# A change to a kernel

A Trainium2 kernel in raw Bass. Each change is traced through the code before it is run; then its result is given, and at the end why.

## The inputs

From the reference program:

~~~python
kernel_name = 'mk_conv_seq_d2_conv_nchw96_679cf8'
~~~

The reference program's inputs, by name, type and shape:

~~~text
x: float32 [32, 96, 56, 56]
L0_conv_conv_w: float32 [96, 1, 7, 7]
L0_conv_conv_b: float32 [96]
L0_conv_ln_g: float32 [96]
L0_conv_ln_b: float32 [96]
L0_conv_w1: float32 [96, 384]
L0_conv_b1: float32 [384]
L0_conv_w2: float32 [384, 96]
L0_conv_b2: float32 [96]
L0_conv_layer_scale: float32 [96, 1, 1]
L1_conv_conv_w: float32 [96, 1, 5, 5]
L1_conv_conv_b: float32 [96]
L1_conv_x_proj_w: float32 [14, 96]
L1_conv_dt_w: float32 [96, 6]
L1_conv_dt_b: float32 [96]
L1_conv_A_logs: float32 [96, 4]
L1_conv_Ds: float32 [96]
~~~

## The kernel

This version passes the check below. Parts that the changes do not touch are left out, as marked.

~~~python
from contextlib import ExitStack
import numpy as np
import concourse.bass as bass
from concourse import mybir
F32 = mybir.dt.float32
F32R = mybir.dt.float32r
ALU = mybir.AluOpType
ACT = mybir.ActivationFunctionType
AX_X = mybir.AxisListType.X
ds = bass.ds
IMAGES, C, H, W = 32, 96, 56, 56
L = H * W
GI = 4
GROUPS = IMAGES // GI
ROWS = 2
TOK = ROWS * W
IMG_BLK = H // ROWS
BLOCKS = GI * IMG_BLK
BLKS = 4
BT = BLKS * TOK
BANDS = L // BT
UNITS = GI * BANDS
BANK = 512
CQ = 4
QUNITS = C // CQ
TW = 4
K1, PAD1 = 7, 3
COLS1 = W + 2 * PAD1
WIN1 = ROWS * COLS1
KT1 = (ROWS + K1 - 1) // ROWS
NWIN1 = (H + 2 * PAD1) // ROWS
TURNS1 = -(-NWIN1 // TW)
SLOTS1 = 6
FF = 4 * C
FT = FF // 128
FS = 2
LN_EPS = 1e-5
CHUNK = 7
CHUNKS = BLOCKS // CHUNK
HELD = 2
K2, PAD2 = 5, 2
COLS2 = W + 2 * PAD2
WIN2 = ROWS * COLS2
KT2 = (ROWS + K2 - 1) // ROWS
NWIN2 = (H + 2 * PAD2) // ROWS
CB = 32
CBS = C // CB
TURNS2 = 2
TW2 = NWIN2 // TURNS2
SLOTS2 = 3
HALVES = 2
SLABS = 3
AHEAD = 5
ZSTEPS = 3
U_SLOTS = 3
U_AHEAD = U_SLOTS
H_SLOTS = 6
Y_LAG = 2
Z_SLOTS = 2
DA_SLOTS = 7
DA_LEAD = 5
Y_SLOTS = 2
N, R = 4, 6
EPS = 1e-9
LOG_EPS = float(np.log(np.float32(EPS)))
TILES = GI * C // 128
STEPS = TILES * N
DT0 = 2 * N * GI
ONE = DT0 + GI * R
XD = ONE + 1
assert (BANDS * STEPS) % DA_SLOTS == 0 and (BANDS * STEPS) % H_SLOTS == 0
assert TILES == CBS and GI * CB == 128
def window_copy(win, ps_stage, n):
    i, part = n // TURNS1, n % TURNS1
    a, z = part * TW, min((part + 1) * TW, NWIN1)
    return (win[:, :, i, a:z].rearrange("p c w -> p w c"),
            ps_stage[n % 2][0:WIN1, 0:(z - a) * C].rearrange("p (w c) -> p w c", c=C))
def layer0(nc, groups, x, t1, consts, x1):
    xrow = x.rearrange("b c h w -> (b c) (h w)")
    ximg = x.rearrange("b c h w -> (b c) h w")
    with ExitStack() as ctx:
        def sb(name, shape, dt=F32):
            return ctx.enter_context(nc.sbuf_tensor(name, shape, dt))
        def pb(name):
            return ctx.enter_context(nc.psum_tensor(name, [128, BANK], F32))
        def sem(name):
            return ctx.enter_context(nc.semaphore(name))
        ident = sb("ident1", [128, 128])
        w1 = sb("w1", [C, FF])
        w1_part = [sb(f"w1_{part}", [C, FF], F32R) for part in ("high", "low")]
        w2 = sb("w2", [128, FT, C])
        w2_part = [sb(f"w2_{part}", [128, FS, C], F32R) for part in ("high", "low")]
        b1 = sb("b1", [128, FT])
        b2 = sb("b2", [C, 1])
        gain = sb("gain", [C, 1])
        shift = sb("shift", [C, 1])
        scale_col = sb("scale_col", [C, 1])
        scale_row = sb("scale_row", [128, C])
        bias_row = sb("bias_row", [TOK, C])
        xpad = sb("xpad", [C, H + 2 * PAD1, COLS1])
        win = sb("win", [WIN1, C, GI, NWIN1])
        taps = [sb(f"taps1_{i}", [128, CQ, KT1, TOK]) for i in range(SLOTS1)]
        conv = sb("conv1", [TOK, BLOCKS, C])
# ... lines 104 to 167 left out
        def staged(k):
            return conv[0:C, :, :].rearrange("p b c -> p (b c)")[:, (k - 1) * L:k * L]
        BORDERS = 4
        TURNS = GI * TURNS1
        TURN = {BANDS * (i - 1) + 3 + k: i * TURNS1 + 2 * k for i in range(1, GI) for k in range(TURNS1 // 2)}
        PREPARED = 5
        last = groups - 1
        HELD_UNITS = range(UNITS - HELD, UNITS)
        @block.sync
        def _(sp):
            c = consts
            loads = [(ident[:, :], c["ident"]), (w1[:, :], c["w1"]),
                     (w2[:, :, :], c["w2"].rearrange("(t p) c -> p t c", p=128)),
                     (b1[:, :], c["b1"]),
# ... lines 182 to 187 left out
            def load_image(f, i):
                sp.dma_start(xpad[:, PAD1:PAD1 + H, PAD1:PAD1 + W],
                             ximg[ds((f * GI + i) * C, C), :, :]).then_inc(xpad_ready, 16)
            def load_taps(q):
                slot = q % SLOTS1
                sp.dma_start(taps[slot][:, :, :, :], t1[q]).then_inc(taps_ready[slot], 16)
            def load_xres(f, u):
                sp.dma_start(xres[u % 2][:, :],
                             xrow[ds((f * GI + u // BANDS) * C, C), (u % BANDS) * BT:(u % BANDS + 1) * BT]
                             ).then_inc(xres_ready[u % 2], 16)
            sp.dma_start(*loads[0]).then_inc(ident_in, 16)
            sp.wait_ge(xpad_zero, BORDERS)
            load_image(0, 0)
            for k in range(1, GI):
                sp.dma_start(staged(k), xrow[k * C:(k + 1) * C, :]).then_inc(staged_in, 16)
            load_taps(0)
            for dst, src in loads[1:]:
                sp.dma_start(dst, src).then_inc(consts_in, 16)
            for q in range(1, SLOTS1):
                load_taps(q)
            load_xres(0, 0)
            load_xres(0, 1)
            def next_image(f):
                sp.wait_ge(win_turned, f * TURNS)
                load_image(f, 0)
            def conv_taps(g, more):
                for q in range(QUNITS):
                    if more or q + SLOTS1 < QUNITS:
                        sp.wait_ge(conv_done, g * QUNITS + q + 1)
                        load_taps((q + SLOTS1) % QUNITS)
            def unit(g, u, more):
                if more and (u == 0 or u % BANDS == BANDS - 1) and (u + 1) // BANDS + 1 < GI:
                    i = (u + 1) // BANDS + 1
                    sp.wait_ge(win_turned, (g + 1) * TURNS + TURNS1 * i)
                    load_image(g + 1, i)
                sp.wait_ge(x1_done, g * UNITS + u + 1)
                sp.dma_start(x1[ds((g * GI + u // BANDS) * C, C), (u % BANDS) * BT:(u % BANDS + 1) * BT],
                             x1o[u % 2][:, :]).then_inc(x1_stored[u % 2], 16)
                if u + 2 < UNITS:
                    load_xres(g, u + 2)
                elif more:
                    load_xres(g + 1, u + 2 - UNITS)
            def group(g, after):
                for u in range(UNITS - HELD):
                    unit(g, u, True)
                if after:
                    next_image(g + 2)
                conv_taps(g + 1, after)
                for u in HELD_UNITS:
                    unit(g, u, True)
            assert last > 1
            next_image(1)
# ... lines 240 to 243 left out
            for u in range(UNITS):
                unit(last, u, False)
            for p in range(2):
                sp.wait_ge(x1_stored[p], 16 * (groups * UNITS // 2 + 1))
        @block.gpsimd
        def _(pool):
# ... lines 250 to 253 left out
            def rstd(g, c):
                pool.wait_ge(ln_var_ready, g * CHUNKS + c + 1)
                nc.gpsimd.tensor_tensor(ln_rstd[c % 2][:, :], ln_var[c % 2][:, :], minus_half[:, :],
                                        ALU.pow).then_inc(rstd_ready, 1)
            def h_low_part(g, u):
                for t in range(FS):
                    pool.wait_ge(h_high_ready, (g * UNITS + u) * FS + t + 1)
                    nc.gpsimd.tensor_tensor(h_low[u % 2][:, t, :], act_h[u % 2][:, t, :], h_high[u % 2][:, t, :],
                                            ALU.subtract).then_inc(h_low_ready[t], 1)
            def unit(g, u):
                h_low_part(g, u)
                for c, step in ln_at[u]:
                    if step == 4:
                        rstd(g, c)
            def group(g):
                for u in range(UNITS - HELD):
                    unit(g, u)
                for c, u in enumerate(HELD_UNITS):
                    unit(g, u)
                    rstd(g + 1, c)
            rstd(0, 0)
# ... lines 275 to 277 left out
            for u in range(UNITS):
                unit(last, u)
        @block.vector
        def _(dve):
# ... lines 282 to 302 left out
            def keep_windows(f, n):
                dve.wait_ge(win_turned, f * TURNS + n + 1)
                nc.vector.tensor_copy(*window_copy(win, ps_stage, n)).then_inc(win_kept_dve, 1)
            def channel_sums(g, k):
                dve.wait_ge(conv_kept, g * QUNITS + 2 * k + 2)
                nc.vector.tensor_reduce(ln_part[:, :, k], conv[:, :, 2 * k * CQ:(2 * k + 2) * CQ], AX_X,
                                        ALU.add).then_inc(ln_part_ready, 1)
            def ln(g, c, step):
# ... lines 311 to 328 left out
                elif step == 4:
                    dve.wait_ge(ln_ss_ready, n)
                    nc.vector.tensor_scalar(ln_var[k][:, :], ln_ss[k][:, :], 1.0 / C, LN_EPS, ALU.mult,
                                            ALU.add).then_inc(ln_var_ready, 1)
                else:
                    dve.wait_ge(rstd_ready, n)
                    nc.vector.tensor_tensor(blocks, blocks, ln_rstd[k][:, :].unsqueeze(2).broadcast_to(wide),
                                            ALU.mult).then_inc(ln_scaled, 1)
            def normed(g, u):
                dve.wait_ge(hn_high_ready, g * UNITS + u + 1)
                nc.vector.tensor_tensor(hn_low[u % 2][:, :], ps_back[0:C, 0:BT], hn_high[u % 2][:, :],
                                        ALU.subtract).then_inc(hn_ready, 1)
            def residual(g, u):
                dve.wait_ge(down_done, g * UNITS + u + 1)
                dve.wait_ge(xres_ready[u % 2], (g * (UNITS // 2) + u // 2 + 1) * 16)
                dve.wait_ge(x1_stored[u % 2], (g * (UNITS // 2) + u // 2 + 1) * 16)
                nc.vector.scalar_tensor_tensor(x1o[u % 2][:, :], ps_down[u % 2][0:C, 0:BT], b2[:, 0:1],
                                               xres[u % 2][:, :], ALU.add, ALU.add).then_inc(x1_done, 1)
            def keep_conv(g):
                for q in range(QUNITS):
                    dve.wait_ge(conv_done, g * QUNITS + q + 1)
                    nc.vector.tensor_tensor(
                        conv[:, :, q * CQ:(q + 1) * CQ].rearrange("p b c -> p c b"),
                        ps_stage[q % 2][0:TOK, 0:CQ * BLOCKS].rearrange("p (c b) -> p c b", c=CQ),
                        bias_row[:, q * CQ:(q + 1) * CQ].unsqueeze(2).broadcast_to([TOK, CQ, BLOCKS]),
                        ALU.add).then_inc(conv_kept, 1)
                    if q > 0 and q % 2 == 0:
                        channel_sums(g, q // 2 - 1)
                channel_sums(g, QUNITS // 2 - 1)
                dve.wait_ge(ln_part_ready, (g + 1) * (QUNITS // 2))
            def begin(g, more, held):
                a, b = HELD_UNITS
                for c, step in ((0, 0), (0, 1), (1, 0), (0, 2), (1, 1), (0, 3), (0, 4), ("windows", 0),
# ... lines 362 to 371 left out
                    elif more:
                        keep_windows(g + 1, step)
            def unit(g, u, more):
                if u + 1 < UNITS:
                    normed(g, u + 1)
# ... lines 377 to 386 left out
            def group(g, after):
                for u in range(UNITS - HELD):
                    unit(g, u, True)
                normed(g, UNITS - 1)
                residual(g, UNITS - HELD - 1)
                keep_conv(g + 1)
                begin(g + 1, after, True)
# ... lines 394 to 411 left out
        def _(act):
            def keep_windows(f, n):
                act.wait_ge(win_turned, f * TURNS + n + 1)
                nc.scalar.activation(*window_copy(win, ps_stage, n), ACT.Copy).then_inc(win_kept_act, 1)
            def square(g, c):
                act.wait_ge(ln_centred, g * CHUNKS + c + 1)
                nc.scalar.activation(sq[c % 2][:, :, :], conv[:, c * CHUNK:(c + 1) * CHUNK, :],
                                     ACT.Square).then_inc(sq_ready, 1)
            def hn_high_part(g, u):
                act.wait_ge(back_done, g * UNITS + u + 1)
                nc.scalar.activation(hn_high[u % 2][:, :], ps_back[0:C, 0:BT],
                                     ACT.Copy).then_inc(hn_high_ready, 1)
            def gelu(g, u):
                if u >= 2:
                    act.wait_ge(down_done, g * UNITS + u - 1)
                for t in range(FT):
                    act.wait_ge(up_done, (g * UNITS + u) * FT + t + 1)
                    nc.scalar.activation(act_h[u % 2][:, t, :], ps_up[t][:, 0:BT], ACT.Gelu,
                                         bias=b1[:, t:t + 1]).then_inc(gelu_done, 1)
            def h_high_part(g, u, t):
                act.wait_ge(gelu_done, (g * UNITS + u) * FT + t + 1)
                nc.scalar.activation(h_high[u % 2][:, t, :], act_h[u % 2][:, t, :], ACT.Copy).then_inc(h_high_ready, 1)
            def begin(g, more, held):
# ... lines 435 to 456 left out
                if more:
                    keep_windows(g + 1, 5)
            def unit(g, u, more):
                gelu(g, u)
                if more and u == 0:
# ... lines 462 to 471 left out
            def group(g, after):
                for u in range(UNITS - HELD):
                    unit(g, u, True)
                hn_high_part(g, UNITS - 1)
                begin(g + 1, after, True)
# ... lines 477 to 487 left out
        def _(pe):
            def turn_windows(f, first, n):
# ... lines 490 to 497 left out
                for j, w in enumerate(range(part * TW, min((part + 1) * TW, NWIN1))):
                    mm = nc.tensor.transpose(ps_stage[n % 2][0:WIN1, j * C:(j + 1) * C],
                                             pixels[:, w * WIN1:(w + 1) * WIN1], ident[0:C, 0:C])
                mm.then_inc(win_turned, 1)
            def convolve(g):
                pe.wait_ge(win_kept_dve, (g + 1) * (TURNS // 2))
                pe.wait_ge(win_kept_act, (g + 1) * (TURNS // 2))
                for q in range(QUNITS):
# ... lines 506 to 508 left out
                    for c in range(CQ):
                        for k in range(KT1):
                            mm = nc.tensor.matmul(
                                ps_stage[q % 2][0:TOK, c * BLOCKS:(c + 1) * BLOCKS],
                                taps[q % SLOTS1][0:WIN1, c, k, :],
# ... lines 514 to 516 left out
            def back(g, u):
                pe.wait_ge(ln_scaled, g * CHUNKS + (u * BLKS + BLKS - 1) // CHUNK + 1)
                if u >= 1:
                    pe.wait_ge(hn_ready, g * UNITS + u)
                for j in range(BLKS):
                    mm = nc.tensor.transpose(ps_back[0:C, j * TOK:(j + 1) * TOK],
                                             conv[:, u * BLKS + j, :], ident[0:TOK, 0:TOK])
                mm.then_inc(back_done, 1)
            def up(g, u):
                pe.wait_ge(hn_ready, g * UNITS + u + 1)
                for t in range(FT):
                    if u > 0:
                        pe.wait_ge(gelu_done, (g * UNITS + u - 1) * FT + t + 1)
                    cols = slice(t * 128, (t + 1) * 128)
                    nc.tensor.matmul(ps_up[t][:, 0:BT], w1_part[0][:, cols], hn_high[u % 2][:, :],
                                     start=True, stop=False)
                    nc.tensor.matmul(ps_up[t][:, 0:BT], w1_part[1][:, cols], hn_high[u % 2][:, :],
                                     start=False, stop=False)
                    nc.tensor.matmul(ps_up[t][:, 0:BT], w1_part[0][:, cols], hn_low[u % 2][:, :],
                                     start=False, stop=True).then_inc(up_done, 1)
            def down(g, u):
                total = ps_down[u % 2][0:C, 0:BT]
                if u >= 2:
                    pe.wait_ge(x1_done, g * UNITS + u - 1)
                for t in range(FS):
                    pe.wait_ge(h_high_ready, (g * UNITS + u) * FS + t + 1)
                    for part in range(2):
                        nc.tensor.matmul(total, w2_part[part][:, t, :], h_high[u % 2][:, t, :],
                                         start=(t == 0 and part == 0), stop=False)
                for t in range(FS, FT):
                    pe.wait_ge(gelu_done, (g * UNITS + u) * FT + t + 1)
                    nc.tensor.matmul(total, w2[:, t, :], act_h[u % 2][:, t, :], start=False, stop=False)
                for t in range(FS):
                    pe.wait_ge(h_low_ready[t], g * UNITS + u + 1)
                    mm = nc.tensor.matmul(total, w2_part[0][:, t, :], h_low[u % 2][:, t, :],
                                          start=False, stop=(t == FS - 1))
                mm.then_inc(down_done, 1)
            def begin(g, more, held):
# ... lines 555 to 569 left out
                if more:
                    for n in (4, 5):
                        turn_windows(g + 1, False, n)
            def unit(g, u, more):
                up(g, u)
                if more and u == 0:
                    for n in (6, 7):
                        turn_windows(g + 1, False, n)
                if u + 1 < UNITS:
                    back(g, u + 1)
                if more and u in TURN:
                    turn_windows(g + 1, False, TURN[u])
                    turn_windows(g + 1, False, TURN[u] + 1)
                if u > 0:
                    down(g, u - 1)
            def group(g, after):
                for u in range(UNITS - HELD):
                    unit(g, u, True)
                back(g, UNITS - 1)
                down(g, UNITS - HELD - 1)
                convolve(g + 1)
                begin(g + 1, after, True)
# ... lines 592 to 595 left out
            for t in range(FT):
                mm = nc.tensor.matmul(ps_down[0][:, t:t + 1], w1[:, t * 128:(t + 1) * 128], shift[:, 0:1],
                                      start=True, stop=True)
            mm.then_inc(shift_done, 1)
# ... lines 600 to 605 left out
            for u in range(UNITS):
                unit(last, u, False)
            down(last, UNITS - 1)
def layer1(nc, groups, x1, t2, consts, out):
    x1img = x1.rearrange("r (h w) -> r h w", h=H)
    bc = nc.dram_tensor("bc_dram", (BANDS, N, 2, GI, BT), F32, kind="Internal").ap()
    with ExitStack() as ctx:
        def sb(name, shape, dt=F32):
            return ctx.enter_context(nc.sbuf_tensor(name, shape, dt))
        def pb(name):
            return ctx.enter_context(nc.psum_tensor(name, [128, BANK], F32))
        def sem(name):
            return ctx.enter_context(nc.semaphore(name))
# ... lines 619 to 621 left out
        one_rows = sb("one_rows", [XD, 1])
        skip = sb("skip", [128, TILES, 128])
        ds_col = sb("ds_col", [128, TILES])
        conv_bias = sb("conv_bias", [128, TILES])
# ... lines 626 to 630 left out
        win = [sb(f"win2_{i}", [WIN2, CB, GI, NWIN2]) for i in range(2)]
        taps = [sb(f"taps2_{i}", [128, CQ, KT2, TOK]) for i in range(SLOTS2)]
        conv = sb("conv2", [TOK, IMG_BLK, GI * C])
        xs = sb("xs", [128, TILES, L])
        xd = sb("xd", [XD, BT])
        z_log = [sb(f"z_log{i}", [128, BT]) for i in range(Z_SLOTS)]
# ... lines 637 to 644 left out
        h_last = sb("h_last", [128, STEPS])
        y = [sb(f"y{i}", [128, BT]) for i in range(Y_SLOTS)]
        ps_front = [pb(f"ps_front{i}") for i in range(2)]
        ps_prep = [pb(f"ps_prep{i}") for i in range(2)]
        ps_q = [pb(f"ps_q{i}") for i in range(2)]
        ps_y = [pb(f"ps_y{i}") for i in range(Y_SLOTS)]
        no_q = ps_q[0][:, BT:BT + 1]
        consts_in = sem("consts2_in")
        prepared = sem("prepared2")
        slab_ready = [sem(f"slab_ready{i}") for i in range(SLABS)]
        taps_ready = [sem(f"taps2_ready{i}") for i in range(SLOTS2)]
        front_done = sem("front_done")
        front_kept = sem("front_kept")
# ... lines 658 to 678 left out
        y_added = sem("y_added")
        y_kept = sem("y_kept")
        y_stored = [sem(f"y_stored{i}") for i in range(Y_SLOTS)]
        block = ctx.enter_context(nc.Block())
        last = groups - 1
        CONSTS = 16 * 6
        BORDERS = 4
        PREPARED = 4 + TILES + 1
        S = BANDS * STEPS
        RUNS = BANDS * TILES
        KEPT = (BANDS - 1) * STEPS
        CONVS = CB // CQ
        turns = [[("turn", cb, i, p) for i in range(GI) for p in range(TURNS2)] for cb in range(CBS)]
        assert len(turns[0]) == CONVS
        units, schedule, backs = [], [[] for _ in range(S)], [[] for _ in range(S)]
        def place(step, unit):
            for piece in range(HALVES if unit[0] == "conv" else 1):
                schedule[step + piece].append((len(units), piece))
            units.append(unit)
        def place_backs(step, runs):
            for t, b in runs:
                backs[step].append(len(units))
                units.append(("back", t, b, 0))
        for k in range(CONVS):
            place(k, turns[0][k])
        for cb in range(CBS):
            for k in range(CONVS):
                if cb + 1 < CBS:
                    step = CONVS + (cb * CONVS + k) * (HALVES + 1)
                else:
                    step = CONVS + cb * CONVS * (HALVES + 1) + k * HALVES
                if step == 3 * STEPS - 1 + (STEPS - 1) % 2 - 1:
                    place_backs(step, [(0, b) for b in range(3)])
# ... lines 712 to 714 left out
                if cb + 1 < CBS:
                    place(step + HALVES, turns[cb + 1][k])
        place_backs(6 * STEPS, [(2, b) for b in range(6)] + [(0, 5), (1, 5)])
        EARLY = len(units)
        place_backs(0, [(t, BANDS - 1) for t in range(TILES)])
        FRONT = len(units)
        assert FRONT == CBS * (GI * TURNS2 + CONVS) + RUNS and max(len(pieces) for pieces in schedule) == 1
        bank = [ps_front[(i + (i >= EARLY)) % 2] for i in range(FRONT)]
        unit_step = [None] * FRONT
        for step in range(S):
            for i, piece in schedule[step]:
                if piece == 0:
                    unit_step[i] = step
        kept_at = [[] for _ in range(S)]
        for step in range(S):
            for i, piece in schedule[step]:
                if units[i][0] == "turn" or piece == HALVES - 1:
                    kept_at[step + 1].append(i)
        turn_unit = [units.index(("turn", k // GI, k % GI, TURNS2 - 1)) for k in range(CBS * GI)]
        conv_unit = [units.index(("conv", k // CONVS, k % CONVS, 0)) for k in range(QUNITS)]
        back_unit = {(t, b): units.index(("back", t, b, 0)) for t in range(TILES) for b in range(BANDS)}
        PROJECT_AT = (0, 0, 1)
        XD_AT = 2
        STORE_XD_AT = 3
        DELTA_AT = (3, 5, 7)
        Z_AT = (4, 6, 8)
        SUM_AT = (7, 9, 11)
        DXS_AT, DXS_NOW = (8, 10), 1
        LOAD_B_AT, LOAD_C_AT, LOAD_C_NOW = (6, 7, 8, 9), (10, 11), {0: 2, 1: 3}
        def z_bank(t):
            return ps_prep[(1 + t) % 2]
        def y_uses(g, r):
            k = r % Y_SLOTS
            return g * len(range(k, RUNS, Y_SLOTS)) + r // Y_SLOTS
        def next_band(g, b):
            return (g, b + 1) if b + 1 < BANDS else (g + 1, 0)
        @block.sync
        def _(sp):
            sp.dma_start(ident[:, :], consts["ident"]).then_inc(ident_in, 16)
            small = [(xproj[:, :, :], consts["xproj"]),
# ... lines 755 to 758 left out
                     (a_neg[:, :, :], consts["a_logs"])]
            def load_slab(f, first, k):
                if k >= SLABS:
                    sp.wait_ge(front_done, f * FRONT + turn_unit[k - SLABS] + 1)
                elif not first:
                    sp.wait_ge(front_done, (f - 1) * FRONT + turn_unit[k - SLABS] + 1)
                rows = slice(CB * (k % SLABS), CB * (k % SLABS) + CB)
                sp.dma_start(xpad[rows, PAD2:PAD2 + H, PAD2:PAD2 + W],
                             x1img[ds((f * GI + k % GI) * C + CB * (k // GI), CB), :, :]
                             ).then_inc(slab_ready[k % SLABS], 16)
            def load_taps(f, first, k):
                if k >= SLOTS2:
                    sp.wait_ge(front_done, f * FRONT + conv_unit[k - SLOTS2] + 1)
                elif not first:
                    sp.wait_ge(front_done, (f - 1) * FRONT + conv_unit[k - SLOTS2] + 1)
                sp.dma_start(taps[k % SLOTS2][:, :, :, :], t2[k]).then_inc(taps_ready[k % SLOTS2], 16)
            loads = [(load_slab, k, turn_unit[k] - TURNS2 + 1) for k in range(CBS * GI)]
            loads += [(load_taps, k, conv_unit[k]) for k in range(QUNITS)]
            loads.sort(key=lambda load: load[2])
            sp.wait_ge(xpad_zero, BORDERS)
            for n, (load, k, _) in enumerate(loads):
                if n == SLABS:
                    for dst, src in small:
                        sp.dma_start(dst, src).then_inc(consts_in, 16)
                load(0, True, k)
            def store(g, r):
                b, t = r // TILES, r % TILES
                sp.wait_ge(y_kept, g * RUNS + r + 2)
                sp.dma_start(out.rearrange("(i c) l -> c i l", c=C)[t * CB:(t + 1) * CB, ds(g * GI, GI),
                                                                    b * BT:(b + 1) * BT],
                             y[r % Y_SLOTS][:, :]).then_inc(y_stored[r % Y_SLOTS], 16)
            def store_xd(f, b):
                sp.wait_ge(xd_ready, f * BANDS + b + 1)
                sp.dma_start(bc[b].rearrange("n k m l -> (n k m) l"), xd[0:DT0, :]).then_inc(xd_stored, 16)
            def row(b, which, n):
                return bc[b, n, which].partition_broadcast(CB)
            def load_b(f, b, n, first=False):
                if first:
                    sp.wait_ge(xd_stored, 16)
                else:
                    sp.wait_ge(u_done, f * S + b * STEPS - N + n + 1)
                sp.dma_start(b_rows[n][:, :], row(b, 0, n)).then_inc(b_in[n], 16)
            def load_c(f, b, n, first=False):
                if not first:
                    sp.wait_ge(hc_done, f * S + b * STEPS - N + n + 1)
                sp.dma_start(c_rows[n][:, :], row(b, 1, n)).then_inc(c_in[n], 16)
            def first_slabs(f):
                for load, k, _ in loads[:SLABS]:
                    load(f, False, k)
            def group(g, ahead, first=False):
                todo = loads[SLABS:] if ahead else []
                for s in range(S):
                    b, j = s // STEPS, s % STEPS
                    f, fb = next_band(g, b)
                    if ahead == 2 and s == S - 2 * STEPS:
                        first_slabs(g + 2)
                    while todo and unit_step[todo[0][2]] <= s + AHEAD:
                        load, k, _ = todo.pop(0)
                        load(g + 1, False, k)
                    if ahead or b + 1 < BANDS:
                        if j == STORE_XD_AT:
                            store_xd(f, fb)
                        if j in LOAD_B_AT:
                            load_b(f, fb, LOAD_B_AT.index(j))
                        if j in LOAD_C_AT:
                            load_c(f, fb, LOAD_C_AT.index(j))
                    if j in LOAD_C_NOW and not (first and b == 0):
                        load_c(g, b, LOAD_C_NOW[j])
                    if s >= N + Y_LAG + 1 and (s - N - Y_LAG - 1) % N == 0:
                        store(g, (s - N - Y_LAG - 1) // N)
                store(g, RUNS - 1)
            assert last > 1
            first_slabs(1)
            store_xd(0, 0)
            for n in range(N):
                load_b(0, 0, n, True)
            for n in range(N):
                load_c(0, 0, n, True)
            group(0, 2, True)
            with sp.Fori(1, last - 1) as g:
                group(g, 2)
            group(last - 1, 1)
            group(last, 0)
            for k in range(Y_SLOTS):
                sp.wait_ge(y_stored[k], (groups * len(range(k, RUNS, Y_SLOTS)) + 1) * 16)
        @block.gpsimd
        def _(pool):
            nc.gpsimd.memset(zeros[:, :], 0.0).then_inc(prepared, 1)
            nc.gpsimd.memset(q_first[:, :], float(np.float32(1) / np.float32(EPS))).then_inc(prepared, 1)
            nc.gpsimd.memset(log_eps[:, 0:1], -LOG_EPS).then_inc(prepared, 1)
            for k in range(Y_SLOTS):
                pool.sem_inc(y_stored[k], 16)
            pool.sem_inc(y_kept, 1)
            pool.sem_inc(h_done, 1)
            pool.sem_inc(gated, 1)
            pool.sem_inc(y_added, H_SLOTS)
            pool.wait_ge(prepared, PREPARED)
            def times_x(f, b, t, first=False):
                pool.wait_ge(delta_ready, f * RUNS + b * TILES + t + 1)
                if not first:
                    pool.wait_ge(u_done, (f * BANDS + b - 1) * STEPS + (t + 1) * N)
                nc.gpsimd.tensor_tensor(dxs[:, t, :], delta[:, t, :], xs[:, t, b * BT:(b + 1) * BT],
                                        ALU.mult).then_inc(dxs_ready, 1)
            def times_b(g, s, first=False):
                b, t, n = s // STEPS, s % STEPS // N, s % N
                if t == 0:
                    pool.wait_ge(b_in[n], (g * BANDS + b + 1) * 16)
                if n == 0:
                    pool.wait_ge(dxs_ready, g * RUNS + s // N + 1)
                if not first:
                    pool.wait_ge(gated, g * S + s - U_SLOTS + 2)
                nc.gpsimd.tensor_tensor(u[s % U_SLOTS][:, :], dxs[:, t, :], b_rows[n][:, :],
                                        ALU.mult).then_inc(u_done, 1)
            def times_c(g, s):
                b, t, n = s // STEPS, s % STEPS // N, s % N
                if t == 0:
                    pool.wait_ge(c_in[n], (g * BANDS + b + 1) * 16)
                pool.wait_ge(h_done, g * S + s + 2)
                if b + 1 < BANDS:
                    nc.gpsimd.tensor_tensor(h_last[:, s % STEPS:s % STEPS + 1], h[s % H_SLOTS][:, BT - 1:BT],
                                            zeros[:, 0:1], ALU.add).then_inc(h_kept, 1)
                    pool.wait_ge(h_kept, g * KEPT + s + 1)
                nc.gpsimd.tensor_tensor(h[s % H_SLOTS][:, :], h[s % H_SLOTS][:, :], c_rows[n][:, :],
                                        ALU.mult).then_inc(hc_done, 1)
            def group(g, more, first=False):
                for s in range(S):
                    b, j = s // STEPS, s % STEPS
                    f, fb = next_band(g, b)
                    prepare = more or b + 1 < BANDS
                    if s > 0:
                        times_c(g, s - 1)
                    if prepare and j in DXS_AT:
                        times_x(f, fb, DXS_AT.index(j))
                    if j == DXS_NOW:
                        times_x(g, b, TILES - 1, b == 0 and first)
                    if prepare and j + U_AHEAD == STEPS - N:
                        pool.wait_ge(xd_stored, (f * BANDS + fb + 1) * 16)
                    if s + U_AHEAD < S:
                        times_b(g, s + U_AHEAD)
                    elif more:
                        times_b(g + 1, s + U_AHEAD - S)
                times_c(g, S - 1)
# ... lines 901 to 909 left out
        def _(dve):
# ... lines 911 to 915 left out
            for t in range(TILES):
                nc.vector.tensor_scalar(skip[:, t, :], ident[:, :], ds_col[:, t:t + 1], None,
                                        ALU.mult).then_inc(prepared, 1)
            dve.wait_ge(a_ready, 1)
            nc.vector.tensor_scalar(a_neg[:, :, :], a_neg[:, :, :], -1.0, None, ALU.mult).then_inc(prepared, 1)
            def sum_delta(f, b, t, first=False):
                n = f * RUNS + b * TILES + t + 1
                dve.wait_ge(z_step, n * ZSTEPS)
                if not first:
                    dve.wait_ge(d_a_ready, (f * BANDS + b - 1) * STEPS + (t + 1) * N)
                    dve.wait_ge(dxs_ready, n - TILES)
                nc.vector.scalar_tensor_tensor(delta[:, t, :], z_bank(t)[:, 0:BT], 0.0, z_log[t % Z_SLOTS][:, :],
                                               ALU.max, ALU.add).then_inc(delta_ready, 1)
            def scan_q(g, s):
                b, j = s // STEPS, s % STEPS
                dve.wait_ge(d_a_ready, g * S + s + 1)
                dve.wait_ge(h_done, g * S + max(s, 1))
                if s > 1:
                    dve.wait_ge(q_kept, g * KEPT + min(s - 1, KEPT))
                first = q_first[:, 0:1] if b == 0 else q_last[:, j:j + 1]
                nc.vector.tensor_tensor_scan(ps_q[s % 2][:, 0:BT], d_a[s % DA_SLOTS][:, :],
                                             no_q.broadcast_to([128, BT]), first,
                                             ALU.mult, ALU.add).then_inc(q_done, 1)
            def keep_q(g, s):
                b, j = s // STEPS, s % STEPS
                if b + 1 < BANDS:
                    dve.wait_ge(q_done, g * S + s + 1)
                    nc.vector.tensor_copy(q_last[:, j:j + 1], ps_q[s % 2][:, BT - 1:BT]).then_inc(q_kept, 1)
            def gate(g, s):
                b = s // STEPS
                dve.wait_ge(q_done, g * S + s + 1)
                if b + 1 < BANDS:
                    dve.wait_ge(q_kept, g * KEPT + s + 1)
                dve.wait_ge(u_done, g * S + s + 1)
                nc.vector.scalar_tensor_tensor(ps_q[s % 2][:, 0:BT], ps_q[s % 2][:, 0:BT], 1.0, u[s % U_SLOTS][:, :],
                                               ALU.min, ALU.mult).then_inc(gated, 1)
            def scan_h(g, s):
                b, j = s // STEPS, s % STEPS
                dve.wait_ge(gated, g * S + s + 2)
                dve.wait_ge(y_added, g * S + s + 1)
                first = zeros[:, 0:1]
                if b > 0:
                    dve.wait_ge(h_kept, g * KEPT + s - STEPS + 1)
                    first = h_last[:, j:j + 1]
                nc.vector.tensor_tensor_scan(h[s % H_SLOTS][:, :], d_a[s % DA_SLOTS][:, :], ps_q[s % 2][:, 0:BT], first,
                                             ALU.mult, ALU.add).then_inc(h_done, 1)
            def group(g, more):
                scan_q(g, 0)
                for s in range(S):
                    b, j = s // STEPS, s % STEPS
                    f, fb = next_band(g, b)
                    keep_q(g, s)
                    gate(g, s)
                    if (more or b + 1 < BANDS) and j in SUM_AT:
                        sum_delta(f, fb, SUM_AT.index(j))
                    if s + 1 < S:
                        scan_q(g, s + 1)
                    scan_h(g, s)
# ... lines 974 to 980 left out
        def _(act):
            def keep_front(f, i):
                kind, cb, k, p = units[i]
                act.wait_ge(front_done, f * FRONT + i + 1)
                if kind == "turn":
                    src = bank[i][0:WIN2, 0:TW2 * CB].rearrange("p (w c) -> p w c", c=CB)
                    dst = win[cb % 2][:, :, k, p * TW2:(p + 1) * TW2].rearrange("p c w -> p w c")
                else:
                    src = bank[i][0:TOK, 0:CQ * BLOCKS].rearrange("p (c i b) -> p c i b", c=CQ, i=GI)
                    dst = conv[:, :, cb * 128:(cb + 1) * 128].rearrange("p b (c i) -> p c i b",
                                                                        i=GI)[:, k * CQ:(k + 1) * CQ, :, :]
                nc.scalar.activation(dst, src, ACT.Copy).then_inc(front_kept, 1)
            def silus(f, burst):
                act.preload_act_table_set("silu_and_others")
                for i in burst:
                    _, t, b, _ = units[i]
                    act.wait_ge(front_done, f * FRONT + i + 1)
                    nc.scalar.activation(xs[:, t, b * BT:(b + 1) * BT], bank[i][:, 0:BT], ACT.Silu,
                                         bias=conv_bias[:, t:t + 1]).then_inc(front_kept, 1)
                act.preload_act_table_set("natural_log_exp_and_others")
            def keep_xd(f, b, first=False):
                act.wait_ge(xd_done, f * BANDS + b + 1)
                if not first:
                    act.wait_ge(z_done, (f * BANDS + b) * TILES)
                    act.wait_ge(xd_stored, (f * BANDS + b) * 16)
                nc.scalar.activation(xd[:, :], ps_prep[0][0:XD, 0:BT], ACT.Identity,
                                     bias=one_rows[:, 0:1]).then_inc(xd_ready, 1)
            def softplus(f, b, t, late, first=False):
                n = (f * RUNS + b * TILES + t) * ZSTEPS
                z = z_log[t % Z_SLOTS][:, :]
                if late:
                    act.wait_ge(z_step, n + 2)
                    nc.scalar.activation(z, z, ACT.Ln, bias=1.0).then_inc(z_step, 1)
                    return
                act.wait_ge(z_done, f * RUNS + b * TILES + t + 1)
                if t >= Z_SLOTS:
                    act.wait_ge(delta_ready, f * RUNS + b * TILES + t - Z_SLOTS + 1)
                elif not first:
                    act.wait_ge(delta_ready, f * RUNS + b * TILES)
                nc.scalar.activation(z, z_bank(t)[:, 0:BT], ACT.Abs).then_inc(z_step, 1)
                act.wait_ge(z_step, n + 1)
                nc.scalar.activation(z, z, ACT.Exp, scale=-1.0).then_inc(z_step, 1)
            def clip_a(g, s, first=False):
                b, t, n = s % S // STEPS, s % STEPS // N, s % N
                if n == 0:
                    act.wait_ge(delta_ready, g * RUNS + s // N + 1)
                if not first:
                    act.wait_ge(h_done, g * S + s - DA_SLOTS + 2)
                nc.scalar.activation(d_a[s % DA_SLOTS][:, :], delta[:, t, :], ACT.Relu, bias=log_eps[:, 0:1],
                                     scale=a_neg[:, t, n:n + 1]).then_inc(clipped, 1)
            def exp_a(g, s):
                act.wait_ge(clipped, g * S + s + 1)
                nc.scalar.activation(d_a[s % DA_SLOTS][:, :], d_a[s % DA_SLOTS][:, :], ACT.Exp,
                                     bias=LOG_EPS).then_inc(d_a_ready, 1)
            def keep_y(g, r):
                act.wait_ge(y_added, g * S + (r + 1) * N + H_SLOTS)
                act.wait_ge(y_stored[r % Y_SLOTS], (y_uses(g, r) + 1) * 16)
                nc.scalar.activation(y[r % Y_SLOTS][:, :], ps_y[r % Y_SLOTS][:, 0:BT], ACT.Copy).then_inc(y_kept, 1)
            def group(g, more):
                for s in range(S):
                    b, j = s // STEPS, s % STEPS
                    f, fb = next_band(g, b)
                    ahead = s + DA_LEAD
                    if more or ahead < S:
                        clip_a(g, ahead)
                    if more:
                        for i in kept_at[s]:
                            keep_front(g + 1, i)
                    if s >= N + Y_LAG and (s - N - Y_LAG) % N == 0:
                        keep_y(g, (s - N - Y_LAG) // N)
                    if more or ahead < S:
                        exp_a(g, ahead)
                    if more or b + 1 < BANDS:
                        if j == XD_AT:
                            keep_xd(f, fb)
                        if j - 1 in Z_AT:
                            softplus(f, fb, Z_AT.index(j - 1), True)
                        if j in Z_AT:
                            softplus(f, fb, Z_AT.index(j), False)
                    if s == 0:
                        silus(g, backs[0])
                    elif more and backs[s]:
                        silus(g + 1, backs[s])
                keep_y(g, RUNS - 1)
            act.preload_act_table_set("natural_log_exp_and_others")
            act.wait_ge(consts_in, CONSTS)
# ... lines 1067 to 1084 left out
            group(last, False)
        @block.tensor
        def _(pe):
            def front_waits(f, i, first=False):
                kind, cb, k, p = units[i]
                need = i if i == EARLY else i - 1
                if kind == "turn":
                    slab = cb * GI + k
                    pe.wait_ge(slab_ready[slab % SLABS], (f * (CBS * GI // SLABS) + slab // SLABS + 1) * 16)
                elif kind == "conv":
                    n = cb * CONVS + k
                    pe.wait_ge(taps_ready[n % SLOTS2], (f * (QUNITS // SLOTS2) + n // SLOTS2 + 1) * 16)
                    need = max(need, units.index(("turn", cb, GI - 1, TURNS2 - 1)) + 1)
                else:
                    need = max(need, units.index(("conv", cb, CONVS - 1, 0)) + 1)
                if need > 0 or not first:
                    pe.wait_ge(front_kept, f * FRONT + need)
            def front(i, piece):
                kind, cb, k, p = units[i]
                if kind == "turn":
                    slab = cb * GI + k
                    rows = slice(CB * (slab % SLABS), CB * (slab % SLABS) + CB)
                    pixels = xpad[rows, :, :].rearrange("p r w -> p (r w)")
                    for w in range(TW2):
                        mm = nc.tensor.transpose(bank[i][0:WIN2, w * CB:(w + 1) * CB],
                                                 pixels[:, (p * TW2 + w) * WIN2:(p * TW2 + w + 1) * WIN2],
                                                 ident[rows, rows])
                else:
                    n = cb * (CB // CQ) + k
                    for c in range(piece * CQ // HALVES, (piece + 1) * CQ // HALVES):
                        for w in range(KT2):
                            mm = nc.tensor.matmul(
                                bank[i][0:TOK, c * BLOCKS:(c + 1) * BLOCKS],
                                taps[n % SLOTS2][0:WIN2, c, w, :],
                                win[cb % 2][:, k * CQ + c, :, w:w + IMG_BLK],
                                start=(w == 0), stop=(w == KT2 - 1))
                if kind == "turn" or piece == HALVES - 1:
                    mm.then_inc(front_done, 1)
            def back(f, i):
                _, t, b, _ = units[i]
                front_waits(f, i)
                for j in range(BLKS):
                    mm = nc.tensor.transpose(bank[i][:, j * TOK:(j + 1) * TOK],
                                             conv[:, b * BLKS + j, t * 128:(t + 1) * 128], ident[0:TOK, 0:TOK])
                mm.then_inc(front_done, 1)
            def project(f, b, t, first=False):
                pe.wait_ge(front_kept, f * FRONT + back_unit[t, b] + 1)
                if t == 0 and not first:
                    pe.wait_ge(delta_ready, f * RUNS + (b - 1) * TILES + 2)
                mm = nc.tensor.matmul(ps_prep[0][0:XD, 0:BT], xproj[:, t, :], xs[:, t, b * BT:(b + 1) * BT],
                                      start=(t == 0), stop=(t == TILES - 1))
                if t == TILES - 1:
                    mm.then_inc(xd_done, 1)
            def delta_rows(f, b, t, first=False):
                if t == 0:
                    pe.wait_ge(xd_ready, f * BANDS + b + 1)
                    if not first:
                        pe.wait_ge(delta_ready, f * RUNS + b * TILES)
                if t == 2:
                    pe.wait_ge(delta_ready, f * RUNS + b * TILES + 1)
                z = z_bank(t)
                nc.tensor.matmul(z[:, 0:BT], dtw[:, t, :], xd[:, :],
                                 start=True, stop=True).then_inc(z_done, 1)
            def add_y(g, s):
                b, t, n = s // STEPS, s % STEPS // N, s % N
                r = b * TILES + t
                total = ps_y[r % Y_SLOTS][:, 0:BT]
                if n == 0:
                    pe.wait_ge(y_kept, g * RUNS + max(r - Y_SLOTS + 1, 0) + 1)
                    nc.tensor.matmul(total, skip[:, t, :], xs[:, t, b * BT:(b + 1) * BT],
                                     start=True, stop=False)
                pe.wait_ge(hc_done, g * S + s + 1)
                nc.tensor.matmul(total, ident[:, :], h[s % H_SLOTS][:, :],
                                 start=False, stop=(n == N - 1)).then_inc(y_added, 1)
            def group(g, more):
                for s in range(S):
                    b, j = s // STEPS, s % STEPS
                    f, fb = next_band(g, b)
                    starts = [i for i, piece in schedule[s] if piece == 0] if more else []
                    burst = backs[s] if more or s == 0 else []
                    if not burst:
                        for i in starts:
                            front_waits(g + 1, i)
                    if s >= Y_LAG:
                        add_y(g, s - Y_LAG)
                    if burst:
                        for i in burst:
                            back(g if s == 0 else g + 1, i)
                        for i in starts:
                            front_waits(g + 1, i)
                    pieces = schedule[s] if more else []
                    if s >= Y_LAG:
                        for i, piece in pieces:
                            front(i, piece)
                    if more or b + 1 < BANDS:
                        for t in range(TILES):
                            if j == PROJECT_AT[t]:
                                project(f, fb, t)
                        if j in DELTA_AT:
                            delta_rows(f, fb, DELTA_AT.index(j))
                    if s < Y_LAG:
                        for i, piece in pieces:
                            front(i, piece)
                for s in range(S - Y_LAG, S):
                    add_y(g, s)
            pe.wait_ge(ident_in, 16)
            for i in range(EARLY):
                if units[i][0] == "back":
                    back(0, i)
                else:
                    front_waits(0, i, True)
                    for piece in range(HALVES if units[i][0] == "conv" else 1):
                        front(i, piece)
            pe.wait_ge(prepared, PREPARED)
            for t in range(TILES):
                project(0, 0, t, True)
            for t in range(TILES):
                delta_rows(0, 0, t, True)
            if last:
                with pe.Fori(0, last) as g:
                    group(g, True)
            group(last, False)
def banded(w, k):
    cols = W + k - 1
    kt = (ROWS + k - 1) // ROWS
    t = np.zeros((C, kt * ROWS, cols, ROWS, W), np.float32)
    for o in range(ROWS):
        for j in range(W):
            t[:, o:o + k, j:j + k, o, j] = w
    t = t.reshape(QUNITS, CQ, kt, ROWS * cols, TOK).transpose(0, 3, 1, 2, 4)
    return np.pad(t, ((0, 0), (0, 128 - ROWS * cols), (0, 0), (0, 0), (0, 0)))
def lay_out(i):
    channel, image = np.divmod(np.arange(128), GI)
    def rows(a):
        a = a.reshape((TILES, CB) + a.shape[1:]).swapaxes(0, 1)
        return np.ascontiguousarray(np.repeat(a, GI, axis=0))
    xproj = np.zeros((128, TILES, XD), np.float32)
    dtw = np.zeros((XD, TILES, 128), np.float32)
# ... lines 1223 to 1225 left out
    for t in range(TILES):
        for p in range(128):
# ... lines 1228 to 1234 left out
            dtw[ONE, t, p] = i["L1_conv_dt_b"][c]
    return {
        "x": i["x"], "t1": banded(i["L0_conv_conv_w"][:, 0], K1), "ident": np.eye(128, dtype=np.float32),
        "w1": i["L0_conv_w1"], "w2": i["L0_conv_w2"], "b1": np.ascontiguousarray(i["L0_conv_b1"].reshape(FT, 128).T), "b2": i["L0_conv_b2"],
# ... lines 1239 to 1245 left out
def program(nc, groups, a, out):
    x1 = nc.dram_tensor("x1_dram", (IMAGES * C, L), F32, kind="Internal").ap()
    layer0(nc, groups, a["x"], a["t1"], a, x1)
    layer1(nc, groups, x1, a["t2"], a, out)
def kernel(**inputs):
    import concourse.bacc as bacc
    from concourse.bass_utils import run_bass_kernel_spmd
    nc = bacc.Bacc("TRN2", target_bir_lowering=False, num_devices=1)
    arrays = {name: np.ascontiguousarray(a) for name, a in lay_out({k: np.asarray(v) for k, v in inputs.items()}).items()}
    a = {name: nc.dram_tensor(f"in_{name}_dram", v.shape, mybir.dt.from_np(v.dtype), kind="ExternalInput").ap()
         for name, v in arrays.items()}
    out = nc.dram_tensor("out_dram", (IMAGES * C, L), F32, kind="ExternalOutput").ap()
    program(nc, GROUPS, a, out)
    r = run_bass_kernel_spmd(nc, [{f"in_{name}_dram": v for name, v in arrays.items()}], core_ids=[0])
    return r.results[0]["out_dram"].reshape(IMAGES, C, H, W)
~~~

## The check

Each version is built for the chip and then run in the instruction-level simulator with its race detector on. The run must end, and the outputs must be finite and agree with the reference within bounds. A version can fail by a data race, a semaphore race, a deadlock, NaN or inf, wrong values, a read of memory that it has not written, or a refusal by the build. The simulator fills memory that was never written with NaN and refuses most reads of bytes that still belong to an earlier tile. The race detector takes semaphore waits and drains, with what follows from them, as order. Queue order serves between TensorE's matmuls and transposes, except in the row-tile case below; on another engine it does not order a compute instruction's write after an earlier compute instruction's read, whatever the distance. It also counts as data races, when nothing orders them, two engines on one PSUM bank and 32-partition quadrant, reads included; two matmuls from different row tiles of one tiling mode into one bank and quadrant; and two Pool instructions in which different Q7 cores both read or both write the same 16 partitions, the cores being counted from each operand's start partition. A wait on an engine's compute instruction covers its earlier compute instructions. Most reads of SBUF or PSUM bytes last written under another tensor's name are refused, padding included.

## Change 1, to the kernel above

~~~diff
--- before.py
+++ after.py
@@ -55,7 +55,7 @@
 U_SLOTS = 3
 U_AHEAD = U_SLOTS
 H_SLOTS = 6
-Y_LAG = 2
+Y_LAG = 3
 Z_SLOTS = 2
 DA_SLOTS = 7
 DA_LEAD = 5
@@ -805,16 +805,18 @@
             def first_slabs(f):
                 for load, k, _ in loads[:SLABS]:
                     load(f, False, k)
+            def begin_at(load, k, unit):
+                last_use = {load_slab: turn_unit, load_taps: conv_unit}[load]
+                slots, pieces = {load_slab: (SLABS, 1), load_taps: (SLOTS2, HALVES)}[load]
+                free = unit_step[last_use[k - slots]] + pieces + 1 if k >= slots else 0
+                return max(unit_step[unit] - AHEAD, free)
             def group(g, ahead, first=False):
-                todo = loads[SLABS:] if ahead else []
+                todo = sorted(loads[SLABS:], key=lambda load: begin_at(*load)) if ahead else []
                 for s in range(S):
                     b, j = s // STEPS, s % STEPS
                     f, fb = next_band(g, b)
                     if ahead == 2 and s == S - 2 * STEPS:
                         first_slabs(g + 2)
-                    while todo and unit_step[todo[0][2]] <= s + AHEAD:
-                        load, k, _ = todo.pop(0)
-                        load(g + 1, False, k)
                     if ahead or b + 1 < BANDS:
                         if j == STORE_XD_AT:
                             store_xd(f, fb)
@@ -826,6 +828,9 @@
                         load_c(g, b, LOAD_C_NOW[j])
                     if s >= N + Y_LAG + 1 and (s - N - Y_LAG - 1) % N == 0:
                         store(g, (s - N - Y_LAG - 1) // N)
+                    while todo and begin_at(*todo[0]) <= s:
+                        load, k, _ = todo.pop(0)
+                        load(g + 1, False, k)
                 store(g, RUNS - 1)
             assert last > 1
             first_slabs(1)
~~~

### Trace

1. Hunks in order.
- `Y_LAG = 3`: layer1 only. It moves `add_y` on TensorE, `keep_y` on ScalarE and `store` on sync, touching `ps_y`, `y`, `h`, `y_added`, `y_kept` and `y_stored`. It also moves the `s >= Y_LAG` split that places `front`.
- `begin_at`, with sorted `todo`: a new order for loads of `xpad` slabs and `taps2`.
- The pop loop moves from early in the step to after `store`, and its test changes.

2. Constants. L = 3136, BT = 448, BANDS = 7, TILES = 3, N = 4, STEPS = 12, S = 84, RUNS = 21, groups = 8.

3. TensorE: does the later `add_y` starve the h ring? `scan_h(s)` waits `y_added >= g*S + s + 1`. With the initial 6, that is the add of s-6, issued at TensorE step s-3. That `add_y` needs `hc_done` of s-6, which follows `scan_h(s-6)`. No cycle. The tail `range(S - Y_LAG, S)` adds 81, 82, 83, and the loop adds 0..80, so all 84 are covered.

4. `ps_y`: the n == 0 add of run r is at TensorE step 4r+3 and waits for keeps 0..r-2. `keep_y(r-2)` is at ScalarE step 4r-1, so it comes earlier. For r = 0 it waits for the keeps of all previous groups. Closed by `pe.wait_ge(y_kept, ...)`.

5. ScalarE keeps: the condition is `s >= 7 and (s - 7) % 4 == 0`. First trip s = 7 gives r = 0. A middle trip s = 47 gives r = 10. The last, s = 83, gives r = 19. Then `keep_y(g, RUNS - 1)` gives r = 20. All 21 runs are kept. `keep_y` of run r waits for the add of 4r+3, at TensorE step 4r+6, before ScalarE step 4r+7.

6. Sync stores: the condition is `s >= 8 and (s - 8) % 4 == 0`. First trip s = 8 gives r = 0; s = 48 gives r = 10; s = 80 gives r = 18. The next would be s = 84, but `range(S)` ends at 83. After the loop there is only `store(g, RUNS - 1)`, which is r = 20. Is run 19 stored elsewhere? At `Y_LAG = 2` the condition was (s-7) % 4, so s = 83 gave r = 19. Now no printed line stores run 19.

7. Consequence in semaphores. Run 19 uses `y[1]`. In group 0 the slot-1 stores are r = 1, 3, ..., 17: nine, not ten. `y_stored[1]` starts at 16 by `pool.sem_inc(y_stored[k], 16)` and reaches 16 + 144 = 160. In group 1, `keep_y(1, 1)` has `y_uses(1, 1)` = 1*10 + 0 = 10 and waits for (10+1)*16 = 176.

8. Can a later store fill the gap? `store(1, 1)` waits `y_kept >= 21 + 1 + 2 = 24`. The count is 1 initial + 21 group 0 keeps + `keep_y(1, 0)` = 23. The missing one is `keep_y(1, 1)` itself. The sync queue stops at s = 12 of group 1 and ScalarE at s = 11, each waiting on the other. Slot-0 stores increment `y_stored[0]`, a different semaphore. Nothing else printed raises `y_stored[1]`.

9. Could group 0 fail earlier? Inside it, slot 1 stays in step: `keep_y(0, 19)` waits for (9+1)*16 = 160, reached once `store(0, 17)` lands. Its data sits in `y[1]` unread, and the wait in step 7 prevents overwriting, so no race comes of it.

10. Loads. Turns of block 0 are at steps 0..7, of block 1 at 10..31 by threes, and of block 2 at 34..55. Slab 3: free = 1+1+1 = 3, unit step 6, so it begins at 3. Slab 11: turn_unit[8] is at step 37, so free is 39; 53-5 = 48 wins. All slab loads precede `first_slabs(g + 2)` at s = 60. Taps: conv k-3 is 6 or 9 steps before conv k and free is 3 after it, so loads come before use. Slot reuse is guarded by `pe`'s `front_done` count, still waited on in `load_slab` and `load_taps`. Slot order is preserved, so `slab_ready` counts keep their meaning. Part of the placement is left out (lines 712 to 714), but nothing here rests on it.

11. `front` at s = 2 now follows the `project` branch. At j = 2 neither `project` nor `delta_rows` is issued, so nothing changes in order except that no `add_y` comes before it. `front_waits` still precedes it. Closed.

12. Weighing: the load reordering and the longer lag look sound. The skipped `store(g, 19)` is certain on every schedule and leaves `keep_y(1, 1)` waiting for 176 with 160 available. The missing output would give wrong or unwritten values, but the run never reaches its end. The forecast is a deadlock in group 1 of layer1.

Verdict before the run: it deadlocks (chance of passing: 2 in 100).

### Result

The version deadlocked.

~~~text
DeadlockException: Deadlock detected!
simulate(): machine quiescent with 6 timeline(s) still parked — deadlock:
  Core 0: SP waits for ACT, ACT waits for SP.
  The program has branches, so an instruction said to be still to come may never run.
  Core 0: SP is stuck at I-21409 (FusedRegOps, just before kernel.py:787): y_kept (Sem183) is 23 and must be >= 24. ACT I-16656 (Activation, kernel.py:1043) adds 1 on each pass of its loop, and ACT is stuck in that loop at I-16721; 41 more instructions would add to it.
  Core 0: ACT is stuck at I-16721 (Activation, kernel.py:1043): y_stored1 (Sem185) is 160 and must be >= 176. SP I-10123 (DMACopy, kernel.py:787) would add 16, but comes 1 instruction after I-21409, where SP is stuck; 26 more instructions would add to it.
  Core 0: PL is stuck at I-11902 (EventSemaphore, just before kernel.py:883): c_in3 (Sem173) is 128 and must be >= 144. SP I-10031 (DMACopy, kernel.py:804) adds 16 on each pass of its loop, and SP is stuck in that loop at I-21409; 20 more instructions would add to it.
  Core 0: DVE is stuck at I-13731 (EventSemaphore, just before kernel.py:941): d_a_ready (Sem164) is 100 and must be >= 101. ACT I-16505 (Activation, kernel.py:1038) adds 1 on each pass of its loop, and ACT is stuck in that loop at I-16721; 162 more instructions would add to it.
  Core 0: PE is stuck at I-19653 (RegisterAlu, just before kernel.py:1162): front_kept (Sem154) is 148 and must be >= 149. ACT I-16512 (Activation, kernel.py:1003) adds 1 on each pass of its loop, and ACT is stuck in that loop at I-16721; 71 more instructions would add to it.
~~~

## Trying a fix

Steps 6 to 8 found this fault. SP waits for y_kept 24 with 23; ACT waits for y_stored1 176 with 160, one store of 16 short after group 0. The tail after sync's loop must issue run 19 as well as run 20.

~~~diff
--- before.py
+++ after.py
@@ -832,5 +832,6 @@
                         load, k, _ = todo.pop(0)
                         load(g + 1, False, k)
-                store(g, RUNS - 1)
+                for r in range((S - Y_LAG - 2) // N, RUNS):
+                    store(g, r)
             assert last > 1
             first_slabs(1)
~~~

With Y_LAG = 3 the loop stores 79 // 4 = 19 runs, 0 to 18, and the tail adds 19 and 20. Slot 1 then gets ten stores per group, so y_stored[1] reaches 176 before keep_y(1, 1). Run 19 waits for y_kept 21 in group 0, reached by keep_y(0, 19), so the tail closes no cycle. The remaining risk is the reordered loads and the placement left out, neither yet run through every group; both look sound. Chance of passing: 91 in 100.

The patched version passed the check.

The run confirms that storing runs 19 and 20 after sync's loop ends the deadlock, and that lag 3 and the reordered loads pass together; neither hunk was tested alone, and the patched version was not run on a chip. The patch cures the fault and gives up nothing of the change. ScalarE's tail `keep_y(g, RUNS - 1)` still names one run only, and the patch leaves it so. It suffices at a lag of 3, but a lag of 4 would skip run 19 there.

## Why change 1 failed

The deciding rule, from the code, is that each `keep_y` wait counts every earlier store of its slot. Before the change, s = 83 was itself a storing step, which protected a tail that names one run only. A chip would hang too: the same semaphore waits can never be met, and the Trainium skill on debugging hangs lists unsatisfiable waits as a cause.

The trace in hindsight. The forecast was right, and steps 6 to 8 decided it. Step 10 has a false count: "conv k-3 is 6 or 9 steps before conv k". From the printed step formulas, convs likely sit at 8 + 3k up to 53, then at 56, 58, 60 and on, so the gaps are 9, 8 (58 - 50), 7 (60 - 53) and 6. All exceed the 3 steps to `free`, so its conclusion stands. That step also says "nothing here rests on it" of the left-out lines, yet the conv placement is in them, so the conv steps rest on a guess. The patched version keeps the lag of 3 and the reordered loads, which settles for the checker the doubts of steps 3, 10 and 11.

To carry over. When a lag constant shifts a strided in-loop condition, list which runs the loop still reaches at its last step and which the tail handles, separately for each queue that uses the lag. Here `keep_y` still reached run 19 in the loop and `store` did not.
